# A change to a kernel

A Trainium2 kernel in raw Bass. Each change is traced through the code before it is run; then its result is given, and at the end why.

## The inputs

From the reference program:

~~~python
kernel_name = 'mk_adj_preln_d2_adj_r2_85e8ca'
~~~

The reference program's inputs, by name, type and shape:

~~~text
x: float32 [32, 256, 256]
adj: float32 [32, 256, 256]
L0_gnn_W: float32 [256, 512]
L1_gnn_W1: float32 [512, 256]
L1_gnn_b1: float32 [512]
L1_gnn_gamma: float32 [512]
L1_gnn_beta: float32 [512]
L1_gnn_W2: float32 [256, 512]
L1_gnn_b2: float32 [256]
~~~

## The kernel

This version passes the check below. Parts that the changes do not touch are left out, as marked.

~~~python
from contextlib import ExitStack
import concourse.bass as bass
from concourse import mybir
ALU = mybir.AluOpType
ACT = mybir.ActivationFunctionType
F32 = mybir.dt.float32
F32R = mybir.dt.float32r
P = 128
EPS_LN = 1e-5
EPS_DEG = 1e-6
TINY = 1.1754944e-38
class Graph:
    def __init__(self, round_, off, total):
        self.round, self.off, self.total = round_, off, total
        self.slot, self.slot4 = off % 2, off % 4
        self.last = isinstance(round_, int) and off == total - 1
        self.exists = not isinstance(round_, int) or 0 <= off < total
    def plus(self, n):
        return Graph(self.round, self.off + n, self.total)
    def index(self):
        return self.round * 4 + self.off
    def count(self, per, part=None):
        return self.round * (4 * per) + (per * self.off + (per if part is None else part))
    def dma_count(self):
        return self.round * 32 + 16 * (self.off // 2 + 1)
    def spread_count(self):
        return self.round * 32 + 16 * ((self.off - 1) // 2)
    def x_count(self):
        return self.round * 16 + 16 * (self.off // 4 + 1)
def gnn_two_layers_kernel(nc, x, xT, adjT, WabT, W1T, b1, gamma, beta, W2T, b2, out):
    B, N, F = x.shape
    O2 = WabT.shape[1]
    HID = W1T.shape[1]
    NC, HC = N // P, HID // P
# ... lines 35 to 39 left out
    with ExitStack() as ctx:
        def sb(name, shape, dt=F32):
            return ctx.enter_context(nc.sbuf_tensor(name, shape, dt))
        def sem(name):
            return ctx.enter_context(nc.semaphore(name))
# ... lines 45 to 82 left out
        HT = sb("HT", [P, NC, N], F32R)
        cnt, cnt1, Be, Be_lo = (sb(n, [P, NC]) for n in ("cnt", "cnt1", "Be", "Be_lo"))
        Be_hi = sb("Be_hi", [P, NC], F32R)
        B_hi, B_lo = sb("B_hi", [P, NC, N + 2], F32R), sb("B_lo", [P, NC, N + 2], F32R)
        A_hi = [sb(f"A_hi{i}", [P, NC, N], F32R) for i in range(4)]
        A_lo = [sb(f"A_lo{i}", [P, NC, N], F32R) for i in range(4)]
        D, Drec = sb("D", [P, NC]), sb("Drec", [P, NC])
        Dn = [sb(f"Dn{i}", [P, NC]) for i in range(4)]
        uT_hi, uT_lo = sb("uT_hi", [P, NC, N], F32R), sb("uT_lo", [P, NC, N], F32R)
        g = sb("g", [P, NC, HID])
        gsum, nmean3, var3 = (sb(n, [P, NC]) for n in ("gsum", "nmean3", "var3"))
        squares = sb("squares", [P, NC, HID])
        ve3, rstd3 = sb("ve3", [P, NC]), sb("rstd3", [P, NC])
        stats3, mv3 = sb("stats3", [P, NC, 6]), sb("mv3", [P, NC, 2])
        ve_last, rstd_last_s = sb("ve_last", [P, NC]), sb("rstd_last", [P, NC])
        gT_hi, gT_lo = sb("gT_hi", [P, NC, HC, P], F32R), sb("gT_lo", [P, NC, HC, P], F32R)
        q = sb("q", [P, NC, F])
        q_hi, q_lo = sb("q_hi", [P, NC, F], F32R), sb("q_lo", [P, NC, F], F32R)
        y = [sb(f"y{i}", [P, NC, F]) for i in range(2)]
        bank = [ctx.enter_context(nc.psum_tensor(f"bank{i}", [P, 512], F32)) for i in range(8)]
        def chunks(t):
            return t[:, :].rearrange("p (c n) -> p c n", c=NC)
        ps_R = [bank[1], bank[2]]
        ps_A = [bank[4], bank[7]]
        ps_gT = [bank[c][:, :].rearrange("p (o n) -> p o n", o=HC) for c in (0, 1)]
        ps_q = [bank[7], bank[6]]
        ps_mean, ps_cb = bank[6][:, 0:F], bank[7][:, 0:F]
        ps_mean1 = [bank[i][:, 0:N] for i in (6, 0, 6)]
        def z_T(g):
            return zT if isinstance(g.round, int) and g.off < 3 else chunks(bank[3])
        def ps_QV(g):
            return [bank[3], bank[5]] if isinstance(g.round, int) and g.off == 1 else [bank[2], bank[3]]
        def ps_uT(g):
            return chunks(bank[3] if g.last else bank[0])
        def ps_w1(g):
            return [bank[4], bank[2]] if g.last else [bank[5], bank[6]]
        def ps_y(g):
            if not isinstance(g.round, int) or g.off < B - 3:
                return [bank[5][:, 0:F], bank[5][:, F:2 * F]]
            return [bank[i][:, 0:F] for i in ((5, 2), (5, 3), (4, 2))[g.off - (B - 3)]]
        w1_loaded, w2_loaded, rows_loaded, y_last_stored = map(sem, ("w1_loaded", "w2_loaded", "rows_loaded", "y_last_stored"))
        wab_loaded = [sem(f"wab_loaded{i}") for i in range(NC)]
        mean_stored = [sem(f"mean_stored{i}") for i in range(2)]
        mean_spread = [sem(f"mean_spread{i}") for i in range(2)]
        x_loaded = [sem(f"x_loaded{i}") for i in range(4)]
        xT_loaded = [sem(f"xT_loaded{i}") for i in range(2)]
        adj_loaded = [sem(f"adj_loaded{i}") for i in range(2)]
        y_stored = [sem(f"y_stored{i}") for i in range(2)]
        names = ("const_zeroed const_ready "
                 "wab_hi_ready wab_ready w1_hi_ready w1_ready w2_scaled w2_sums_ready w2_centred cb_summed cb_ready w2_mean_ready w2g_ready stats3_ready mv3_ready ve_last_ready rstd_last_ready y_last_ready y_last_done w2_hi_ready w2_ready "
                 "mean1_ready QV_ready R_ready A_ready uT_ready w1out_ready gT_ready q_ready y_ready "
                 "adj_hi_ready QV_copied uT_hi_ready B_hi_ready g_ready hT_hi_ready gT_hi_ready A_hi_ready "
                 "h2_ready q_hi_ready "
                 "V_lo_ready stats1_ready mv1_ready uT_lo_ready HT_ready cnt1_ready Be_ready Be_hi_ready Be_lo_ready y_done conv1_ready "
                 "B_lo_ready nmean3_ready var3_ready deg_ready rdeg_ready agg_ready gT_lo_ready x1_ready "
                 "stats2_ready mv2_ready hT_lo_ready A_lo_ready Drec_ready Dn_ready h2_hi_ready qf_ready "
                 "adj_lo_ready w_lo_ready ve1_ready rstd1_ready zT_ready ve3_ready rstd3_ready ve2_ready rstd2_ready "
                 "norm2_ready x1b_ready h2_lo_ready q_lo_ready ypart_ready").split()
        s = {n: sem(n) for n in names}
        (const_zeroed, const_ready,
         wab_hi_ready, wab_ready, w1_hi_ready, w1_ready, w2_scaled, w2_sums_ready, w2_centred, cb_summed, cb_ready, w2_mean_ready, w2g_ready, stats3_ready, mv3_ready, ve_last_ready, rstd_last_ready, y_last_ready, y_last_done, w2_hi_ready, w2_ready,
         mean1_ready, QV_ready, R_ready, A_ready, uT_ready, w1out_ready, gT_ready, q_ready, y_ready,
         adj_hi_ready, QV_copied, uT_hi_ready, B_hi_ready, g_ready, hT_hi_ready, gT_hi_ready, A_hi_ready,
         h2_ready, q_hi_ready,
         V_lo_ready, stats1_ready, mv1_ready, uT_lo_ready, HT_ready, cnt1_ready, Be_ready, Be_hi_ready, Be_lo_ready, y_done, conv1_ready,
         B_lo_ready, nmean3_ready, var3_ready, deg_ready, rdeg_ready, agg_ready, gT_lo_ready, x1_ready,
         stats2_ready, mv2_ready, hT_lo_ready, A_lo_ready, Drec_ready, Dn_ready, h2_hi_ready, qf_ready,
         adj_lo_ready, w_lo_ready, ve1_ready, rstd1_ready, zT_ready, ve3_ready, rstd3_ready, ve2_ready, rstd2_ready,
         norm2_ready, x1b_ready, h2_lo_ready, q_lo_ready, ypart_ready) = (s[n] for n in names)
        LOOP_FROM, LOOP_ROUNDS = 1, (B - 5) // 4
        def run(eng, step, fill, drain):
            for part in fill:
                part()
            with eng.Fori(0, LOOP_ROUNDS) as r:
                for j in range(4):
                    step(Graph(r, LOOP_FROM + j, B))
            for b in range(LOOP_FROM + 4 * LOOP_ROUNDS, B - 2):
                step(Graph(0, b, B))
            drain()
        g0, g1, g2, g3, g4 = (Graph(0, k, B) for k in range(5))
        z0, z1, z2 = (Graph(0, B - 3 + k, B) for k in range(3))
        block = ctx.enter_context(nc.Block())
        @block.sync
        def _(sp):
            def load_x(g):
                if g.plus(-4).exists:
                    sp.wait_ge(x1_ready, g.plus(-4).count(1))
                sp.dma_start(x_s[g.slot4][:, :, :], x_v[g.index()]).then_inc(x_loaded[g.slot4], 16)
            def load_xT(g):
                if g.plus(-2).exists:
                    sp.wait_ge(zT_ready, g.plus(-2).count(1))
                sp.dma_start(xT_s[g.slot][:, :, :], xT_v[g.index()]).then_inc(xT_loaded[g.slot], 16)
            def load_adj(g):
                if g.plus(-2).exists:
                    sp.wait_ge(w_lo_ready, g.plus(-2).count(1))
                sp.dma_start(adjT_s[g.slot][:, :, :], adjT_v[g.index()]).then_inc(adj_loaded[g.slot], 16)
            def store_means(g):
                sp.wait_ge(mv1_ready, g.count(1))
                sp.dma_start(mean_row[g.slot][:, :], mv1[g.slot][:, :, 0],
                             allow_slow_non_contiguous=True).then_inc(mean_stored[g.slot], 16)
            def spread_means(g):
                sp.wait_ge(mean_stored[g.slot], g.spread_count())
                sp.dma_start(mean_bc[g.slot][:, :],
                             mean_row[g.slot][:, :].unsqueeze(1).to_broadcast([1, P, N])).then_inc(mean_spread[g.slot], 16)
            def store_y(g):
                sp.wait_ge(y_done, g.count(1))
                sp.dma_start(out_v[g.index()], y[g.slot][:, :, :]).then_inc(y_stored[g.slot], 16)
            def step(b):
                done, far, next_ = b.plus(-1), b.plus(3), b.plus(4)
                if next_.exists:
                    load_x(next_)
                if far.exists:
                    load_xT(far)
                    load_adj(far)
                    spread_means(far)
                if done.exists:
                    store_y(done)
                if next_.exists:
                    store_means(next_)
# ... lines 202 to 222 left out
            def drain():
                store_y(z0)
                store_y(z1)
                for c in range(NC):
                    sp.wait_ge(y_last_done, c + 1)
                    sp.dma_start(out_v[z2.index()][:, c, :], y[z2.slot][:, c, :]).then_inc(y_last_stored, 16)
                for g in (z0, z1):
                    sp.wait_ge(y_stored[g.slot], g.dma_count())
                sp.wait_ge(y_last_stored, 16 * NC)
            run(sp, step, [fill, lambda: step(g0)], drain)
        @block.gpsimd
        def _(pool):
# ... lines 235 to 248 left out
            def w1_low():
                pool.wait_ge(w1_hi_ready, 1)
                for k in range(NC):
                    for o in range(2):
                        cols = slice(o * F, (o + 1) * F)
                        i = pool.tensor_tensor(W1_lo[:, k, cols], W1T_raw[:, k, cols], W1_hi[:, k, cols].bitcast(F32),
                                               ALU.subtract)
                i.then_inc(w1_ready, 1)
            def gamma_mean():
                pool.wait_ge(w2_loaded, 48)
                pool.tensor_tensor(gamma_n[:, :], gamma_s[:, :], per_hidden[:, 0:HC], ALU.mult).then_inc(w2_scaled, 1)
            def w2_centre(o):
                pool.tensor_tensor(W2c[:, o, :], W2g[:, o, :], w2_mean[:, :], ALU.subtract).then_inc(w2_centred, 1)
            def w2_low():
                pool.wait_ge(w2_hi_ready, 1)
                for o in range(HC):
                    i = pool.tensor_tensor(W2_lo[:, o, :], W2c[:, o, :], W2_hi[:, o, :].bitcast(F32), ALU.subtract)
                i.then_inc(w2_ready, 1)
            def B_low_first():
                pool.wait_ge(Be_lo_ready, 1)
                pool.tensor_tensor(B_lo[:, :, 0:N], HT[:, :, :].bitcast(F32),
                                   Be_lo[:, :].unsqueeze(2).to_broadcast([P, NC, N]), ALU.mult).then_inc(B_lo_ready, NC)
            def q_low(g):
                for c in range(NC):
                    pool.wait_ge(q_hi_ready, g.count(NC, c + 1))
                    pool.tensor_tensor(q_lo[:, c, :], q[:, c, :], q_hi[:, c, :].bitcast(F32),
                                       ALU.subtract).then_inc(q_lo_ready, 1)
            def norm2(g):
                pool.wait_ge(mv2_ready, g.count(1))
                pool.tensor_tensor(ve2[:, :], mv2[:, :, 1], eps_ln[:, :], ALU.add)
                pool.tensor_tensor(nm2[:, :], mv2[:, :, 0], neg_one[:, :], ALU.mult).then_inc(ve2_ready, 1)
                pool.wait_ge(ve2_ready, g.count(1))
                pool.tensor_tensor(rstd2[:, :], ve2[:, :], neg_half[:, :], ALU.pow).then_inc(rstd2_ready, 1)
                pool.wait_ge(rstd2_ready, g.count(1))
                pool.tensor_tensor(nmr2[:, :], nm2[:, :], rstd2[:, :], ALU.mult).then_inc(norm2_ready, 1)
            def adj_low(g):
                pool.wait_ge(adj_hi_ready, g.count(1))
                pool.tensor_tensor(adj_lo[:, :, :], adjT_s[g.slot][:, :, :], adj_hi[:, :, :].bitcast(F32),
                                   ALU.subtract).then_inc(adj_lo_ready, 1)
            def h2_low(g):
                pool.wait_ge(h2_hi_ready, g.count(1))
                pool.tensor_tensor(h2_lo[:, :, :], h2[:, :, :], h2_hi[:, :, :].bitcast(F32),
                                   ALU.subtract).then_inc(h2_lo_ready, 1)
            def rstd_1(g):
                if g.plus(-1).exists:
                    pool.wait_ge(rstd1_ready, g.plus(-1).count(1))
                pool.wait_ge(mv1_ready, g.count(1))
                pool.tensor_tensor(ve1[:, :], mv1[g.slot][:, :, 1], eps_ln[:, :], ALU.add).then_inc(ve1_ready, 1)
                pool.wait_ge(ve1_ready, g.count(1))
                if g.plus(-2).exists:
                    pool.wait_ge(V_lo_ready, g.plus(-2).count(NC))
                pool.tensor_tensor(rstd1[g.slot][:, :], ve1[:, :], neg_half[:, :], ALU.pow).then_inc(rstd1_ready, 1)
            def rstd_3(g):
                pool.wait_ge(var3_ready, g.count(1))
                pool.tensor_tensor(ve3[:, :], var3[:, :], eps_ln[:, :], ALU.add).then_inc(ve3_ready, 1)
                pool.wait_ge(ve3_ready, g.count(1))
                pool.tensor_tensor(rstd3[:, :], ve3[:, :], neg_half[:, :], ALU.pow).then_inc(rstd3_ready, 1)
            def w_low(g):
                pool.wait_ge(B_hi_ready, g.count(1))
                pool.tensor_tensor(B_lo[:, :, N:N + 1], adjT_s[g.slot][:, :, 0:1],
                                   B_hi[:, :, N:N + 1].bitcast(F32), ALU.subtract).then_inc(w_lo_ready, 1)
            def x1_b2(g):
                pool.wait_ge(x1_ready, g.count(1))
                if g.plus(-2).exists:
                    pool.wait_ge(y_stored[g.slot], g.plus(-2).dma_count())
                pool.tensor_tensor(y[g.slot][:, :, :], x1[:, :, :], b2_bc[:, :, :],
                                   ALU.add).then_inc(x1b_ready, 1)
            def y_part(g):
                pool.wait_ge(x1b_ready, g.count(1))
                pool.wait_ge(h2_ready, g.count(1))
                pool.tensor_tensor(y[g.slot][:, :, :], y[g.slot][:, :, :], h2[:, :, :],
                                   ALU.add).then_inc(ypart_ready, 1)
# ... lines 321 to 339 left out
            def fill():
# ... lines 341 to 350 left out
                rstd_1(g2)
                pool.wait_ge(w2g_ready, 1)
                pool.wait_ge(w2_mean_ready, 1)
                pool.wait_ge(h2_lo_ready, 1)
                w2_centre(0)
# ... lines 356 to 370 left out
            def rstd_last(c):
                pool.wait_ge(mv3_ready, c + 1)
                pool.tensor_tensor(ve_last[:, c:c + 1], mv3[:, c, 1:2], eps_ln[:, c:c + 1], ALU.add).then_inc(ve_last_ready, 1)
                pool.wait_ge(ve_last_ready, c + 1)
                pool.tensor_tensor(rstd_last_s[:, c:c + 1], ve_last[:, c:c + 1], neg_half[:, c:c + 1],
                                   ALU.pow).then_inc(rstd_last_ready, 1)
            def drain():
                q_low(z0)
                norm2(z2)
                rstd_3(z1)
                q_low(z1)
                x1_b2(z2)
                y_part(z2)
                rstd_last(0)
                rstd_last(1)
            run(pool, step, [fill], drain)
        @block.scalar
        def _(act):
            def wab_high(k):
                act.wait_ge(wab_loaded[k], 16)
                act.activation(Wab_hi[:, k, :], WabT_raw[:, k, :], ACT.Copy).then_inc(wab_hi_ready, 1)
            def w1_high():
                act.wait_ge(w1_loaded, 16)
                act.activation(W1_hi[:, :, :], W1T_raw[:, :, :], ACT.Copy).then_inc(w1_hi_ready, 1)
            def mean_copy():
                act.wait_ge(w2_sums_ready, 1)
                act.activation(w2_mean[:, :], ps_mean, ACT.Copy).then_inc(w2_mean_ready, 1)
            def w2_scale():
                for o in range(HC):
                    i = act.activation(W2g[:, o, :], W2T_raw[:, o, :], ACT.Copy, scale=gamma_s[:, o:o + 1])
                i.then_inc(w2g_ready, 1)
            def w2_high():
                act.wait_ge(w2_centred, HC)
                act.activation(W2_hi[:, :, :], W2c[:, :, :], ACT.Copy).then_inc(w2_hi_ready, 1)
            def cb_copy():
                act.wait_ge(cb_summed, 1)
                act.activation(cb_bc[:, :], ps_cb, ACT.Copy).then_inc(cb_ready, 1)
            def V_high(g, c):
                act.wait_ge(rstd1_ready, g.count(1))
                act.wait_ge(QV_ready, g.count(NC, c + 1))
                act.activation(V_hi[:, c, 0:F], ps_QV(g)[c][:, F:2 * F], ACT.Copy,
                               scale=rstd1[g.slot][:, c:c + 1])
            def Q_copy(g, c):
                if isinstance(g.round, int) and g.off == 1:
                    act.wait_ge(agg_ready, g0.count(1))
                act.activation(Q1[:, c, :], ps_QV(g)[c][:, 0:F], ACT.Copy,
                               scale=rstd1[g.slot][:, c:c + 1]).then_inc(QV_copied, 1)
            def A_high(g, c):
                act.wait_ge(A_ready, g.count(NC, c + 1))
                act.activation(A_hi[g.slot4][:, c, :], ps_A[c][:, 0:N], ACT.Copy).then_inc(A_hi_ready, 1)
            def gT_high(g, c):
                act.wait_ge(gT_ready, g.count(NC, c + 1))
                act.activation(gT_hi[:, c, :, :], ps_gT[c], ACT.Copy).then_inc(gT_hi_ready, 1)
            def uT_high(g):
                act.wait_ge(uT_ready, g.count(1))
                act.activation(uT_hi[:, :, :], ps_uT(g), ACT.Copy).then_inc(uT_hi_ready, 1)
            def q_high(g, c):
                act.wait_ge(qf_ready, g.count(NC, c + 1))
                act.activation(q_hi[:, c, :], q[:, c, :], ACT.Copy).then_inc(q_hi_ready, 1)
            def hT_high(g):
                act.wait_ge(zT_ready, g.count(1))
                act.activation(hT_hi[g.slot][:, :, :], z_T(g)[:, :, :], ACT.Relu).then_inc(hT_hi_ready, 1)
            def relu_g(g_, c):
                act.wait_ge(conv1_ready, g_.count(NC, c + 1))
                act.activation(g[:, c, :], g[:, c, :], ACT.Relu, accum_out=gsum[:, c:c + 1]).then_inc(g_ready, 1)
            def adj_high(g):
                act.wait_ge(adj_loaded[g.slot], g.dma_count())
                if g.plus(-1).exists:
                    act.wait_ge(R_ready, g.plus(-1).count(NC))
                act.activation(adj_hi[:, :, :], adjT_s[g.slot][:, :, :], ACT.Copy).then_inc(adj_hi_ready, 1)
            def mean_3(g):
                act.wait_ge(g_ready, g.count(NC))
                act.activation(nmean3[:, :], gsum[:, :], ACT.Copy,
                               scale=-(HID ** -1.5)).then_inc(nmean3_ready, 1)
            def h_2(g):
                act.wait_ge(norm2_ready, g.count(1))
                for c in range(NC):
                    i = act.activation(h2[:, c, :], x1[:, c, :], ACT.Relu, scale=rstd2[:, c:c + 1],
                                       bias=nmr2[:, c:c + 1])
                i.then_inc(h2_ready, 1)
            def h2_high(g):
                act.wait_ge(h2_ready, g.count(1))
                act.activation(h2_hi[:, :, :], h2[:, :, :], ACT.Copy).then_inc(h2_hi_ready, 1)
            def squares_3(g_):
                act.wait_ge(nmean3_ready, g_.count(1))
                for c in range(NC):
                    i = act.activation(squares[:, c, :], g[:, c, :], ACT.Square, scale=HID ** -0.5,
                                       bias=nmean3[:, c:c + 1], accum_out=var3[:, c:c + 1])
                i.then_inc(var3_ready, 1)
            def Be_high(g):
                act.wait_ge(Be_ready, g.count(1))
                act.activation(Be_hi[:, :], Be[:, :], ACT.Copy).then_inc(Be_hi_ready, 1)
            def B_high(g):
                act.wait_ge(Be_ready, g.count(1))
                if g.plus(-1).exists:
                    act.wait_ge(A_ready, g.plus(-1).count(NC))
                act.activation(B_hi[:, :, N:N + 1], adjT_s[g.slot][:, :, 0:1], ACT.Copy)
                for c in range(NC):
                    i = act.activation(B_hi[:, c, 0:N], HT[:, c, :].bitcast(F32), ACT.Copy, scale=Be[:, c:c + 1])
                i.then_inc(B_hi_ready, 1)
            def B_low(g):
                act.wait_ge(Be_lo_ready, g.count(1))
                for c in range(NC):
                    act.activation(B_lo[:, c, 0:N], HT[:, c, :].bitcast(F32), ACT.Copy,
                                   scale=Be_lo[:, c:c + 1]).then_inc(B_lo_ready, 1)
            def step(b):
# ... lines 477 to 489 left out
            def round_from_adj(b):
# ... lines 491 to 493 left out
                if b.exists:
                    for c in range(NC):
                        relu_g(b, c)
                if b.exists:
                    gT_high(b, 0)
                if first.exists:
                    A_high(first, 1)
                if b.exists:
                    gT_high(b, 1)
                    mean_3(b)
                if first.exists:
# ... lines 505 to 540 left out
                Q_copy(g1, 1)
                cb_copy()
                B_high(g1)
                uT_high(g0)
                hT_high(g2)
                w2_high()
                A_high(g1, 0)
                round_from_adj(g0)
            def drain():
                uT_high(z1)
                B_low(z2)
                q_high(z0, 0)
                q_high(z0, 1)
                relu_g(z1, 0)
                A_high(z2, 0)
                relu_g(z1, 1)
                A_high(z2, 1)
                gT_high(z1, 0)
                h_2(z2)
                h2_high(z2)
                gT_high(z1, 1)
                mean_3(z1)
                squares_3(z1)
                uT_high(z2)
                q_high(z1, 0)
                q_high(z1, 1)
                relu_g(z2, 0)
                relu_g(z2, 1)
                gT_high(z2, 0)
                gT_high(z2, 1)
                q_high(z2, 0)
                q_high(z2, 1)
            run(act, step, [fill], drain)
        @block.vector
        def _(dve):
            def wab_low(k):
                dve.wait_ge(wab_hi_ready, k + 1)
                dve.tensor_tensor(Wab_lo[:, k, :], WabT_raw[:, k, :], Wab_hi[:, k, :].bitcast(F32),
                                  ALU.subtract).then_inc(wab_ready, 1)
            def low_half(ready, count, out_, whole, hi, lo_ready):
                dve.wait_ge(ready, count)
                dve.tensor_tensor(out_, whole, hi.bitcast(F32), ALU.subtract).then_inc(lo_ready, 1)
            def V_low(g, c):
                dve.wait_ge(QV_copied, g.count(NC, c + 1))
                dve.scalar_tensor_tensor(out=V_lo[:, c, :], in0=ps_QV(g)[c][:, F:2 * F],
                                         scalar=rstd1[g.slot][:, c:c + 1], in1=V_hi[:, c, 0:F].bitcast(F32),
                                         op0=ALU.mult, op1=ALU.subtract).then_inc(V_lo_ready, 1)
            def final_q(g, c):
                dve.wait_ge(q_ready, g.count(NC, c + 1))
                dve.scalar_tensor_tensor(out=q[:, c, :], in0=ps_q[c][:, 0:F], scalar=rstd3[:, c:c + 1],
                                         in1=cb_bc[:, :], op0=ALU.mult, op1=ALU.add).then_inc(qf_ready, 1)
            def conv1(g_, c):
                dve.wait_ge(w1out_ready, g_.count(NC, c + 1))
                dve.scalar_tensor_tensor(out=g[:, c, :], in0=ps_w1(g_)[c][:, :], scalar=Dn[g_.slot4][:, c:c + 1],
                                         in1=b1_bc[:, :], op0=ALU.mult, op1=ALU.add).then_inc(conv1_ready, 1)
            def A_low(g, c):
                dve.wait_ge(A_hi_ready, g.count(NC, c + 1))
                dve.tensor_scalar(D[:, c:c + 1], ps_A[c][:, N:N + 1], TINY, None, ALU.max)
                dve.tensor_tensor(A_lo[g.slot4][:, c, :], ps_A[c][:, 0:N],
                                  A_hi[g.slot4][:, c, :].bitcast(F32), ALU.subtract).then_inc(A_lo_ready, 1)
            def D_rec(g):
                dve.wait_ge(A_lo_ready, g.count(NC))
                dve.reciprocal(Drec[:, :], D[:, :]).then_inc(Drec_ready, 1)
            def D_n(g):
                dve.wait_ge(Drec_ready, g.count(1))
                dve.scalar_tensor_tensor(out=Dn[g.slot4][:, :], in0=D[:, :], scalar=TINY, in1=Drec[:, :],
                                         op0=ALU.is_gt, op1=ALU.mult).then_inc(Dn_ready, 1)
            def hT_low(g):
                dve.wait_ge(hT_hi_ready, g.count(1))
                dve.scalar_tensor_tensor(out=hT_lo[g.slot][:, :, :], in0=z_T(g)[:, :, :], scalar=0.0,
                                         in1=hT_hi[g.slot][:, :, :].bitcast(F32), op0=ALU.max,
                                         op1=ALU.subtract).then_inc(hT_lo_ready, 1)
            def by_chunk(t):
                return t[:, :, :].rearrange("p f (c n) -> p f c n", c=NC)
            def node_row(t):
                return t[:, :].rearrange("p (n c) -> p c n", c=NC)
            def centre_xT(g):
                first_three = isinstance(g.round, int) and g.off < 3
                dve.wait_ge(xT_loaded[g.slot], g.dma_count())
                if first_three:
                    dve.wait_ge(mean1_ready, g.count(1))
                else:
                    dve.wait_ge(mean_spread[g.slot], g.spread_count())
                if g.plus(-1).exists:
# ... lines 625 to 634 left out
            def stats_1(g):
                if g.plus(-2).exists:
                    dve.wait_ge(rstd1_ready, g.plus(-2).count(1))
                dve.wait_ge(x_loaded[g.slot4], g.x_count())
                for c in range(NC):
                    i = dve.bn_stats(stats1[:, c, :], x_s[g.slot4][:, c, :])
                i.then_inc(stats1_ready, 1)
                dve.wait_ge(stats1_ready, g.count(1))
            def aggr_1(g):
                for c in range(NC):
                    i = dve.bn_aggr(mv1[g.slot][:, c, :], stats1[:, c, :])
                i.then_inc(mv1_ready, 1)
            def degrees(g):
                for c in range(NC):
                    dve.wait_ge(R_ready, g.count(NC, c + 1))
                    i = dve.tensor_scalar(deg[:, c:c + 1], ps_R[c][:, F:F + 1], EPS_DEG, None, ALU.max)
                i.then_inc(deg_ready, 1)
            def deg_rec(g):
                dve.wait_ge(deg_ready, g.count(1))
                dve.reciprocal(rdeg[:, :], deg[:, :]).then_inc(rdeg_ready, 1)
            def aggregate(g):
                dve.wait_ge(rdeg_ready, g.count(1))
                for c in range(NC):
                    i = dve.scalar_tensor_tensor(out=ps_R[c][:, 0:F], in0=ps_R[c][:, 0:F], scalar=rdeg[:, c:c + 1],
                                                 in1=Q1[:, c, :], op0=ALU.mult, op1=ALU.add)
                i.then_inc(agg_ready, 1)
            def residual(g):
                dve.wait_ge(agg_ready, g.count(1))
                if g.plus(-1).exists:
                    dve.wait_ge(x1b_ready, g.plus(-1).count(1))
                for c in range(NC):
                    i = dve.scalar_tensor_tensor(out=x1[:, c, :], in0=ps_R[c][:, 0:F], scalar=0.0,
                                                 in1=x_s[g.slot4][:, c, :], op0=ALU.max, op1=ALU.add)
                i.then_inc(x1_ready, 1)
            def stats_2(g):
                dve.wait_ge(x1_ready, g.count(1))
                for c in range(NC):
                    i = dve.bn_stats(stats2[:, c, :], x1[:, c, :])
                i.then_inc(stats2_ready, 1)
            def aggr_2(g):
                for c in range(NC):
                    i = dve.bn_aggr(mv2[:, c, :], stats2[:, c, :])
                i.then_inc(mv2_ready, 1)
            def H_T(g):
                dve.wait_ge(adj_loaded[g.slot], g.dma_count())
                if g.plus(-1).exists:
                    dve.wait_ge(A_ready, g.plus(-1).count(NC))
                for c in range(NC):
                    i = dve.tensor_scalar(HT[:, c, :], adjT_s[g.slot][:, c, :], 0.0, None, ALU.not_equal,
                                          ALU.add, accum_out=cnt[:, c:c + 1])
                i.then_inc(HT_ready, 1)
            def count_1(g):
                dve.wait_ge(HT_ready, g.count(1))
                dve.tensor_scalar(cnt1[:, :], cnt[:, :], 1.0, None, ALU.max).then_inc(cnt1_ready, 1)
            def B_e(g):
                dve.wait_ge(cnt1_ready, g.count(1))
                dve.reciprocal(Be[:, :], cnt1[:, :]).then_inc(Be_ready, 1)
            def Be_high(g):
                dve.wait_ge(Be_ready, g.count(1))
                dve.tensor_copy(Be_hi[:, :], Be[:, :]).then_inc(Be_hi_ready, 1)
            def Be_low(g):
                low_half(Be_hi_ready, g.count(1), Be_lo[:, :], Be[:, :], Be_hi[:, :], Be_lo_ready)
            def B_low(g):
                dve.wait_ge(Be_lo_ready, g.count(1))
                for c in range(NC):
                    dve.tensor_scalar(B_lo[:, c, 0:N], HT[:, c, :].bitcast(F32), Be_lo[:, c:c + 1], None,
                                      ALU.mult).then_inc(B_lo_ready, 1)
            def gT_low(g, c):
                low_half(gT_hi_ready, g.count(NC, c + 1), gT_lo[:, c, :, :], ps_gT[c], gT_hi[:, c, :, :], gT_lo_ready)
            def uT_low(g):
                low_half(uT_hi_ready, g.count(1), uT_lo[:, :, :], ps_uT(g), uT_hi[:, :, :], uT_lo_ready)
            def h2_low(g):
                low_half(h2_hi_ready, g.count(1), h2_lo[:, :, :], h2[:, :, :], h2_hi[:, :, :], h2_lo_ready)
            def final_y(g):
                dve.wait_ge(y_ready, g.count(1))
                dve.wait_ge(ypart_ready, g.count(1))
                for c in range(NC):
                    i = dve.scalar_tensor_tensor(out=y[g.slot][:, c, :], in0=ps_y(g)[c],
                                                 scalar=Dn[g.slot4][:, c:c + 1], in1=y[g.slot][:, c, :],
                                                 op0=ALU.mult, op1=ALU.add)
                i.then_inc(y_done, 1)
            def step(b):
                done, first, ahead, next_ = b.plus(-1), b.plus(1), b.plus(2), b.plus(4)
# ... lines 718 to 732 left out
                if b.exists:
                    dve.wait_ge(Dn_ready, b.count(1))
                    conv1(b, 0)
                if ahead.exists:
                    hT_low(ahead)
                if b.exists:
                    conv1(b, 1)
                if first.exists:
                    residual(first)
# ... lines 742 to 749 left out
                if b.exists:
                    gT_low(b, 0)
                if first.exists:
                    A_low(first, 1)
                if done.exists:
                    final_y(done)
                if b.exists:
                    gT_low(b, 1)
                if ahead.exists:
                    B_e(ahead)
# ... lines 760 to 772 left out
            def fill():
# ... lines 774 to 820 left out
                dve.wait_ge(Dn_ready, 1)
                conv1(g0, 0)
                hT_low(g2)
                conv1(g0, 1)
                residual(g1)
                stats_2(g1)
# ... lines 827 to 830 left out
                count_1(g2)
                gT_low(g0, 0)
                A_low(g1, 1)
                gT_low(g0, 1)
                B_e(g2)
                stats_1(g4)
# ... lines 837 to 839 left out
                V_low(g2, 0)
                D_n(g1)
                Be_low(g2)
                V_low(g2, 1)
            def stats_3(c):
                dve.wait_ge(g_ready, z2.count(NC, c + 1))
                dve.bn_stats(stats3[:, c, :], g[:, c, :]).then_inc(stats3_ready, 1)
            def aggr_3(c):
                dve.bn_aggr(mv3[:, c, :], stats3[:, c, :]).then_inc(mv3_ready, 1)
            def final_q_last(c):
                dve.wait_ge(rstd_last_ready, c + 1)
                dve.wait_ge(q_ready, z2.count(NC, c + 1))
                dve.scalar_tensor_tensor(out=q[:, c, :], in0=ps_q[c][:, 0:F], scalar=rstd_last_s[:, c:c + 1],
                                         in1=cb_bc[:, :], op0=ALU.mult, op1=ALU.add).then_inc(qf_ready, 1)
            def q_low(c):
                low_half(q_hi_ready, z2.count(NC, c + 1), q_lo[:, c, :], q[:, c, :], q_hi[:, c, :], q_lo_ready)
            def final_y_last(c):
                dve.wait_ge(y_last_ready, c + 1)
                dve.wait_ge(ypart_ready, z2.count(1))
                dve.scalar_tensor_tensor(out=y[z2.slot][:, c, :], in0=ps_y(z2)[c], scalar=Dn[z2.slot4][:, c:c + 1],
                                         in1=y[z2.slot][:, c, :], op0=ALU.mult, op1=ALU.add).then_inc(y_last_done, 1)
            def drain():
                uT_low(z1)
                degrees(z2)
                dve.wait_ge(rstd3_ready, z0.count(1))
                final_q(z0, 0)
                deg_rec(z2)
                final_q(z0, 1)
                aggregate(z2)
                dve.wait_ge(Dn_ready, z1.count(1))
                conv1(z1, 0)
                residual(z2)
                stats_2(z2)
                dve.wait_ge(stats2_ready, z2.count(1))
                aggr_2(z2)
                conv1(z1, 1)
                A_low(z2, 0)
                A_low(z2, 1)
                D_rec(z2)
                gT_low(z1, 0)
                D_n(z2)
                h2_low(z2)
                gT_low(z1, 1)
                final_y(z0)
                uT_low(z2)
                dve.wait_ge(rstd3_ready, z1.count(1))
                final_q(z1, 0)
                final_q(z1, 1)
                dve.wait_ge(Dn_ready, z2.count(1))
                conv1(z2, 0)
                conv1(z2, 1)
                stats_3(0)
                dve.wait_ge(stats3_ready, 1)
                gT_low(z2, 0)
                aggr_3(0)
                stats_3(1)
                dve.wait_ge(stats3_ready, 2)
                gT_low(z2, 1)
                aggr_3(1)
                final_y(z1)
                final_q_last(0)
                q_low(0)
                final_q_last(1)
                q_low(1)
                final_y_last(0)
                final_y_last(1)
            run(dve, step, [fill], drain)
        @block.tensor
        def _(pe):
            def product(out_, pairs):
                for n, (lhsT, rhs) in enumerate(pairs):
                    i = pe.matmul(out_[:, 0:rhs.shape[-1]], lhsT, rhs, start=n == 0, stop=n == len(pairs) - 1)
                return i
            def three(lhs_hi, lhs_lo, rhs_hi, rhs_lo):
                return [pair for k in range(NC)
                        for pair in ((lhs_hi(k), rhs_hi(k)), (lhs_hi(k), rhs_lo(k)), (lhs_lo(k), rhs_hi(k)))]
            def part(c):
                return slice(c * P, (c + 1) * P)
            def w2_sums():
                pe.wait_ge(w2_scaled, 1)
                product(ps_mean, [(gamma_n[:, o:o + 1].to_broadcast([P, P]), W2T_raw[:, o, :])
                                  for o in range(HC)]).then_inc(w2_sums_ready, 1)
            def cb_sum():
                pe.wait_ge(A_lo_ready, g0.count(NC))
                product(ps_cb, [(beta_s[:, o:o + 1].to_broadcast([P, P]), W2T_raw[:, o, :])
                                for o in range(HC)]).then_inc(cb_summed, 1)
            def warm_up(n):
                for _ in range(n):
                    pe.transpose(bank[7][:, 0:P], ones[:, :], ident[:, :])
            def mean_row(g):
                pe.wait_ge(mv1_ready, g.count(1))
                if g.off == 2:
                    pe.wait_ge(w2_mean_ready, 1)
                for c in range(NC):
                    i = pe.transpose(ps_mean1[g.off][:, part(c)], mv1[g.slot][:, c, 0:1].to_broadcast([P, P]),
                                     ident[:, :])
                i.then_inc(mean1_ready, 1)
            def uT(g):
                pe.wait_ge(h2_lo_ready, g.count(1))
                pe.wait_ge(A_lo_ready, g.count(NC))
                for f in range(NC):
                    i = product(ps_uT(g)[:, f, :], three(
                        lambda k: h2_hi[:, k, part(f)], lambda k: h2_lo[:, k, part(f)],
                        lambda k: A_hi[g.slot4][:, k, :], lambda k: A_lo[g.slot4][:, k, :]))
                i.then_inc(uT_ready, 1)
            def R(g):
                pe.wait_ge(V_lo_ready, g.count(NC))
                pe.wait_ge(adj_lo_ready, g.count(1))
                for c in range(NC):
                    product(ps_R[c], three(
                        lambda k: adj_hi[:, k, part(c)], lambda k: adj_lo[:, k, part(c)],
                        lambda k: V_hi[:, k, :], lambda k: V_lo[:, k, :])).then_inc(R_ready, 1)
            def A(g, c):
                if c == 0:
                    pe.wait_ge(B_hi_ready, g.count(1))
                elif isinstance(g.round, int) and g.off == 1:
                    pe.wait_ge(cb_ready, 1)
                for e in range(NC):
                    pe.matmul(ps_A[c][:, 0:N + 2], HT[:, e, part(c)], B_hi[:, e, :], start=e == 0, stop=False)
                for e in range(NC):
                    if c == 0:
                        if e == 0:
                            pe.wait_ge(w_lo_ready, g.count(1))
                        pe.wait_ge(B_lo_ready, g.count(NC, e + 1))
                    i = pe.matmul(ps_A[c][:, 0:N + 2], HT[:, e, part(c)], B_lo[:, e, :], start=False, stop=e == NC - 1)
                i.then_inc(A_ready, 1)
            def hidden(g):
                pe.wait_ge(uT_lo_ready, g.count(1))
                if not g.plus(-1).exists:
                    pe.wait_ge(w1_ready, 1)
                for c in range(NC):
                    if c == 1:
                        if not g.plus(-1).exists:
                            pe.wait_ge(zT_ready, g2.count(1))
                        elif g.last:
                            pe.wait_ge(y_done, z0.count(1))
                        else:
                            pe.wait_ge(qf_ready, g.plus(-1).count(NC))
                    product(ps_w1(g)[c], three(
                        lambda f: uT_hi[:, f, part(c)], lambda f: uT_lo[:, f, part(c)],
                        lambda f: W1_hi[:, f, :], lambda f: W1_lo[:, f, :])).then_inc(w1out_ready, 1)
            def y_out(g):
                pe.wait_ge(q_lo_ready, g.count(NC))
                if g.plus(1).exists:
                    pe.wait_ge(conv1_ready, g.plus(1).count(NC, 1))
                for c in range(NC):
                    i = product(ps_y(g)[c], three(
                        lambda k: A_hi[g.slot4][:, k, part(c)], lambda k: A_lo[g.slot4][:, k, part(c)],
                        lambda k: q_hi[:, k, :], lambda k: q_lo[:, k, :]))
                i.then_inc(y_ready, 1)
            def g_transposed(g_, c):
                pe.wait_ge(g_ready, g_.count(NC, c + 1))
                if g_.plus(1).exists and c == 1:
                    pe.wait_ge(x1_ready, g_.plus(1).count(1))
                for o in range(HC):
                    i = pe.transpose(ps_gT[c][:, o, :], g[:, c, part(o)], ident[:, :])
                i.then_inc(gT_ready, 1)
            def y_half(g, k):
                pe.wait_ge(q_lo_ready, g.count(NC, k + 1))
                for c in range(NC):
                    pairs = [(A_hi[g.slot4][:, k, part(c)], q_hi[:, k, :]), (A_hi[g.slot4][:, k, part(c)], q_lo[:, k, :]),
                             (A_lo[g.slot4][:, k, part(c)], q_hi[:, k, :])]
                    for n, (lhsT, rhs) in enumerate(pairs):
                        i = pe.matmul(ps_y(g)[c], lhsT, rhs, start=k == 0 and n == 0, stop=k == 1 and n == 2)
                    if k == 1 and g.last:
                        i.then_inc(y_last_ready, 1)
                if k == 1 and not g.last:
                    i.then_inc(y_ready, 1)
            def QV(g):
                pe.wait_ge(hT_lo_ready, g.count(1))
                if not g.plus(-1).exists:
                    pe.wait_ge(wab_ready, NC)
                if g.plus(-1).exists and not (isinstance(g.round, int) and g.off == 1):
                    pe.wait_ge(x1_ready, g.plus(-1).count(1))
                for c in range(NC):
                    product(ps_QV(g)[c], three(
                        lambda f: hT_hi[g.slot][:, f, part(c)], lambda f: hT_lo[g.slot][:, f, part(c)],
                        lambda f: Wab_hi[:, f, :], lambda f: Wab_lo[:, f, :])).then_inc(QV_ready, 1)
            def q_raw(g, c):
                if c == 0:
                    if not g.plus(-1).exists:
                        pe.wait_ge(w2_ready, 1)
                    if g.plus(1).exists:
                        pe.wait_ge(A_lo_ready, g.plus(1).count(NC))
                    else:
                        pe.wait_ge(qf_ready, z1.count(NC))
                pe.wait_ge(gT_lo_ready, g.count(NC, c + 1))
                product(ps_q[c], [
                    pair for o in range(HC) for pair in (
                        (gT_hi[:, c, o, :], W2_hi[:, o, :]), (gT_hi[:, c, o, :], W2_lo[:, o, :]),
                        (gT_lo[:, c, o, :], W2_hi[:, o, :]))]).then_inc(q_ready, 1)
            def round_from_R(b):
                done, first, ahead = b.plus(-1), b.plus(1), b.plus(2)
# ... lines 1033 to 1041 left out
                if b.exists:
                    for c in range(NC):
                        g_transposed(b, c)
                if ahead.exists:
                    QV(ahead)
# ... lines 1047 to 1049 left out
            def step(b):
                uT(b)
                round_from_R(b)
# ... lines 1053 to 1063 left out
                QV(g1)
                mean_row(g2)
                cb_sum()
                uT(g0)
                round_from_R(g0)
            def drain():
                uT(z1)
                R(z2)
                A(z2, 0)
                hidden(z1)
                A(z2, 1)
                pe.wait_ge(conv1_ready, z1.count(NC, 1))
                pe.wait_ge(x1_ready, z2.count(1))
                y_half(z0, 0)
                g_transposed(z1, 0)
                g_transposed(z1, 1)
                y_half(z0, 1)
                q_raw(z1, 0)
                uT(z2)
                q_raw(z1, 1)
                hidden(z2)
                y_half(z1, 0)
                g_transposed(z2, 0)
                y_half(z1, 1)
                g_transposed(z2, 1)
                q_raw(z2, 0)
                q_raw(z2, 1)
                y_half(z2, 0)
                y_half(z2, 1)
            run(pe, step, [fill], drain)
def kernel(x, adj, L0_gnn_W, L1_gnn_W1, L1_gnn_b1, L1_gnn_gamma, L1_gnn_beta, L1_gnn_W2, L1_gnn_b2):
    import numpy as np
    import concourse.bacc as bacc
    from concourse.bass_utils import run_bass_kernel_spmd
    x = np.ascontiguousarray(x)
    F = x.shape[2]
    W = np.asarray(L0_gnn_W)
    arrays = {
        "x": x,
        "xT": np.ascontiguousarray(np.transpose(x, (0, 2, 1))),
        "adjT": np.ascontiguousarray(np.transpose(np.asarray(adj), (0, 2, 1))),
        "WabT": np.ascontiguousarray(W.reshape(W.shape[0], 2, F).transpose(2, 1, 0).reshape(F, -1)),
        "W1T": np.ascontiguousarray(np.asarray(L1_gnn_W1).T),
# ... lines 1107 to 1113 left out
    args = [nc.dram_tensor(n, a.shape, mybir.dt.from_np(a.dtype), kind="ExternalInput").ap()
            for n, a in arrays.items()]
    args.append(nc.dram_tensor("out", x.shape, F32, kind="ExternalOutput").ap())
# ... lines 1117 to 1120 left out
~~~

## The check

Each version is built for the chip and then run in the instruction-level simulator with its race detector on. The run must end, and the outputs must be finite and agree with the reference within bounds. A version can fail by a data race, a semaphore race, a deadlock, NaN or inf, wrong values, a read of memory that it has not written, or a refusal by the build. The simulator fills memory that was never written with NaN and refuses most reads of bytes that still belong to an earlier tile. The race detector takes semaphore waits and drains, with what follows from them, as order. Queue order serves between TensorE's matmuls and transposes, except in the row-tile case below; on another engine it does not order a compute instruction's write after an earlier compute instruction's read, whatever the distance. It also counts as data races, when nothing orders them, two engines on one PSUM bank and 32-partition quadrant, reads included; two matmuls from different row tiles of one tiling mode into one bank and quadrant; and two Pool instructions in which different Q7 cores both read or both write the same 16 partitions, the cores being counted from each operand's start partition. A wait on an engine's compute instruction covers its earlier compute instructions. Most reads of SBUF or PSUM bytes last written under another tensor's name are refused, padding included.

## Change 1, to the kernel above

~~~diff
--- before.py
+++ after.py
@@ -554,11 +554,11 @@
                 relu_g(z1, 0)
                 A_high(z2, 0)
                 relu_g(z1, 1)
+                gT_high(z1, 0)
                 A_high(z2, 1)
-                gT_high(z1, 0)
+                gT_high(z1, 1)
                 h_2(z2)
                 h2_high(z2)
-                gT_high(z1, 1)
                 mean_3(z1)
                 squares_3(z1)
                 uT_high(z2)
@@ -566,7 +566,6 @@
                 q_high(z1, 1)
                 relu_g(z2, 0)
                 relu_g(z2, 1)
-                gT_high(z2, 0)
                 gT_high(z2, 1)
                 q_high(z2, 0)
                 q_high(z2, 1)
@@ -699,6 +698,9 @@
                 for c in range(NC):
                     dve.tensor_scalar(B_lo[:, c, 0:N], HT[:, c, :].bitcast(F32), Be_lo[:, c:c + 1], None,
                                       ALU.mult).then_inc(B_lo_ready, 1)
+            def gT_high(g, c):
+                dve.wait_ge(gT_ready, g.count(NC, c + 1))
+                dve.tensor_copy(gT_hi[:, c, :, :], ps_gT[c]).then_inc(gT_hi_ready, 1)
             def gT_low(g, c):
                 low_half(gT_hi_ready, g.count(NC, c + 1), gT_lo[:, c, :, :], ps_gT[c], gT_hi[:, c, :, :], gT_lo_ready)
             def uT_low(g):
@@ -869,17 +871,17 @@
                 dve.wait_ge(Dn_ready, z1.count(1))
                 conv1(z1, 0)
                 residual(z2)
+                conv1(z1, 1)
                 stats_2(z2)
                 dve.wait_ge(stats2_ready, z2.count(1))
                 aggr_2(z2)
-                conv1(z1, 1)
+                gT_low(z1, 0)
                 A_low(z2, 0)
                 A_low(z2, 1)
                 D_rec(z2)
-                gT_low(z1, 0)
+                gT_low(z1, 1)
                 D_n(z2)
                 h2_low(z2)
-                gT_low(z1, 1)
                 final_y(z0)
                 uT_low(z2)
                 dve.wait_ge(rstd3_ready, z1.count(1))
@@ -888,19 +890,20 @@
                 dve.wait_ge(Dn_ready, z2.count(1))
                 conv1(z2, 0)
                 conv1(z2, 1)
+                gT_high(z2, 0)
+                gT_low(z2, 0)
                 stats_3(0)
                 dve.wait_ge(stats3_ready, 1)
-                gT_low(z2, 0)
                 aggr_3(0)
+                gT_low(z2, 1)
                 stats_3(1)
                 dve.wait_ge(stats3_ready, 2)
-                gT_low(z2, 1)
                 aggr_3(1)
-                final_y(z1)
                 final_q_last(0)
                 q_low(0)
                 final_q_last(1)
                 q_low(1)
+                final_y(z1)
                 final_y_last(0)
                 final_y_last(1)
             run(dve, step, [fill], drain)
@@ -1076,18 +1079,18 @@
                 pe.wait_ge(x1_ready, z2.count(1))
                 y_half(z0, 0)
                 g_transposed(z1, 0)
+                y_half(z0, 1)
                 g_transposed(z1, 1)
-                y_half(z0, 1)
                 q_raw(z1, 0)
                 uT(z2)
                 q_raw(z1, 1)
                 hidden(z2)
+                g_transposed(z2, 0)
                 y_half(z1, 0)
-                g_transposed(z2, 0)
-                y_half(z1, 1)
                 g_transposed(z2, 1)
                 q_raw(z2, 0)
                 q_raw(z2, 1)
+                y_half(z1, 1)
                 y_half(z2, 0)
                 y_half(z2, 1)
             run(pe, step, [fill], drain)
~~~

### Trace

1. Hunks in order, all in the drains or in a new helper.
- ACT, z1: `gT_high(z1, 0)` moves before `A_high(z2, 1)`, and `gT_high(z1, 1)` before `h_2(z2)`.
- ACT, z2: `gT_high(z2, 0)` is removed; `gT_high(z2, 1)` stays.
- DVE: new `gT_high`, a `tensor_copy` from bank 0 or 1 to `gT_hi`, incrementing `gT_hi_ready`.
- DVE, z1: `conv1(z1, 1)`, `gT_low(z1, 0)` and `gT_low(z1, 1)` move earlier.
- DVE, z2: `gT_high(z2, 0)` is added after `conv1(z2, 1)`; `gT_low` and `final_y(z1)` are reordered.
- PE: `y_half(z0, 1)` moves between the z1 transposes, `g_transposed(z2, 0)` before `y_half(z1, 0)`, and `y_half(z1, 1)` after `q_raw(z2, 1)`.

2. ACT z1 order: can it block? `gT_high(z1, 0)` needs PE's `g_transposed(z1, 0)`, which needs `relu_g(z1, 0)` and `x1_ready` of z2. DVE issues `residual(z2)` before its first `gT_low`. PE issues `A(z2, 1)` earlier still, so neither that transpose nor `A_high(z2, 1)` depends on a later ACT item. `gT_high(z1, 1)` needs `relu_g(z1, 1)`, already issued, and PE's `y_half(z0, 1)`, fed by Pool's leading `q_low(z0)`. No cycle.

3. DVE z1 order: `gT_low(z1, 0)` stands before `A_low(z2, 0)`. PE reaches `A_lo_ready` only in `q_raw(z1, 0)`, after both transposes. ACT's z1 copies need none of the moved DVE items except `conv1(z1, 1)`, now earlier. `h2_low(z2)` still precedes what `uT(z2)` feeds. Closed.

4. PSUM on the early PE part: `y_half(z0, ...)` writes banks 5 and 2. The drain waits for `conv1_ready` of z1, chunk 0 (bank 5), and `x1_ready` of z2 (bank 2). `q_raw(z1, 1)` writes bank 6, read by `conv1(z1, 1)`; `g_transposed(z1, 1)` waits `g_ready`, whose relu waited `conv1_ready`. z1's y groups use banks 5 and 3. Bank 3 also held `uT(z2)`, whose readers finish before `hidden(z2)` passes `uT_lo_ready`. Holding the groups open across z2's chunk 1 transposes (bank 1) and q products (7, 6) clears none of their bits.

5. New copy's operands: VectorE may read PSUM fp32 and write SBUF. Bank 0 is ready by `gT_ready >= 2(B-1)+1`. Overwriting `gT_hi[:, 0]` follows `q_raw(z1, 0)`, since PE issues that before `hidden(z2)` and DVE has waited on z2's `w1out_ready`. Legal and ordered.

6. Does `gT_hi_ready` still count in order? It stands at 2(B-1) after z1. The new DVE copy of chunk 0 adds one. ACT's `gT_high(z2, 1)` adds one after `gT_ready >= 2B`. DVE's `gT_low(z2, 0)` waits `gT_hi_ready >= 2B-1`. Is ACT's increment held behind DVE's? ACT waits only on PE's second transpose; PE has passed `y_half(z1, 0)`, fed by z1's q, and waited `g_ready = 2B` from `relu_g(z2, 1)`. That reaches back to `conv1(z2, 1)`, the instruction before DVE's copy. Nothing on that chain waits for the copy. If DVE is slow, ACT's chunk-1 increment meets the 2B-1 wait while chunk 0 is unwritten. Queue order does not supply the missing wait: the Trainium skill's VectorE page warns that its DRAIN does not make a same-engine read-after-write safe. This is a semaphore race, present through missing order whichever increment lands first.

7. `q_raw(z2, c)` waits `gT_lo_ready`, incremented only by DVE. The 2B wait in `gT_low(z2, 1)` needs both increments, so chunk 1 is sound.

8. Delayed `y_half(z1, 1)`: it reads `q_hi[:, 1]` and `q_lo[:, 1]` of z1. ACT's `q_high(z2, 1)` overwrites `q_hi[:, 1]` after `qf_ready = 2B`, from `final_q_last(1)`, which waits `q_ready = 2B` from `q_raw(z2, 1)`. PE now issues `y_half(z1, 1)` after that product, so its reads are not covered. `final_y(z1)`, which waits `y_ready`, stands after `q_low(1)` and gives no earlier order. A write-after-read data race follows, on `q_hi[:, 1]` and likewise `q_lo[:, 1]`. Chunk 0 was read by `y_half(z1, 0)`, ahead of `q_raw(z2, 0)`, and closes.

9. Tail deadlock check: `final_y(z1)` needs `y_half(z1, 1)`, which waits for z1's q and in PE's queue also follows `q_raw(z2, 1)`; the `gT_low` of z2 that the q products wait for stand before `final_y(z1)` on DVE. `rstd_last` on Pool needs `x1_b2(z2)`, hence z0's store, whose `final_y(z0)` is earlier. All waits can be met.

10. Two faults hold: the shared `gT_hi_ready` count (step 6) and the q overwrite (step 8). Both follow from missing order on every schedule. The `gT_hi_ready` wait comes first in time, before z2's q exists, so the forecast is a semaphore race, with a data race as the next possibility.

Verdict before the run: it fails with a semaphore race (chance of passing: 3 in 100).

### Result

The version failed with a semaphore race.

~~~text
SemaphoreRace: Activation (I-1402) increments semaphore 156:gT_hi_ready from 63 to 64 and is not ordered after DVE (I-2402)'s wait for it >= 63, which can be met by DVE (I-2400) (incremented it to 63) and also by this update: on hardware the wait may pass after either.
~~~

## Trying a fix

Step 6 found it: I-1402 is `gT_high(z2, 1)` (63 to 64), I-2400 the DVE copy, I-2402 the `gT_low(z2, 0)` wait. ACT must wait for the copy's count. Step 8's q overwrite needs `y_half(z1, 1)` ahead of `q_raw(z2, 1)`; that keeps it behind `q_raw(z2, 0)`.

~~~diff
--- before.py
+++ after.py
@@ -567,4 +567,5 @@
                 relu_g(z2, 0)
                 relu_g(z2, 1)
+                act.wait_ge(gT_hi_ready, z2.count(NC, 1))
                 gT_high(z2, 1)
                 q_high(z2, 0)
@@ -1090,6 +1091,6 @@
                 g_transposed(z2, 1)
                 q_raw(z2, 0)
+                y_half(z1, 1)
                 q_raw(z2, 1)
-                y_half(z1, 1)
                 y_half(z2, 0)
                 y_half(z2, 1)
~~~

ACT's increment to 64 now follows the DVE increment to 63, and that copy needs only the first transpose, so no cycle forms. `q_ready` at 2B now covers the chunk 1 reads. The PE wait for `q_lo_ready` at 2B-2 may meet the DVE increment to 2B-1, but that follows Pool's counted ones through `rstd_last_ready`. A fault in left-out lines is the small remaining risk. Chance of passing: 90 in 100.

The patched version passed the check.

The pass confirms both edits together; neither was tested alone, and the patched version was not run on a chip. The patch cures the fault. It gives up ACT's free chunk 1 copy and part of the delay of `y_half(z1, 1)`. "ACT must wait": a separate semaphore for the DVE copy would also serve. "needs only the first transpose": in its queue the copy also follows `conv1(z2, 1)`.

## Why change 1 failed

The rule that decides is the one behind the message: an increment that a wait does not count, but that can also meet it in place of a counted one, must be ordered after the wait, or after the increments that the wait does count. In the first kernel ACT made both increments of `z2` in chunk order. In change 1 the DVE makes the one to 63, and nothing orders ACT's increment for chunk 1 after it or after the DVE's wait.

A chip could be harmed (not run): if ACT's increment came first, DVE could subtract a `gT_hi` chunk still in flight.

The trace in hindsight. Step 6 decided it, and it holds: it named the pair that was reported. Step 8's second fault also follows from the code, but the failing run stopped before showing it. The patched version has the second edit in place from the start, so no run shows that fault alone. The pass bears out step 9's finding of no deadlock only for the patched version, which has one more wait on ACT and another order on PE. No deciding step rested on left-out lines.

To carry over. When one increment of a counted semaphore moves to another engine while its sibling stays, check whether the sibling's increment can reach the earlier count first; if nothing orders the sibling's increment after the moved one or after the wait for the earlier count, make the sibling wait for the moved one's count, or give the moved one its own semaphore and recount the remaining waits.
